# A change to a kernel

A Trainium2 kernel in raw Bass. Each change is traced through the code before it is run; then its result is given, and at the end why.

## The inputs

From the reference program:

~~~python
kernel_name = 'mk_gnn_preln_d4_gnn_r16_e114c2'
~~~

The reference program's inputs, by name, type and shape:

~~~text
x: float32 [6250, 128]
src: int32 [100000]
dst: int32 [100000]
edge_attr_128: float32 [100000, 128]
edge_attr_3: float32 [100000, 3]
edge_weight: float32 [100000]
L0_gnn_W_self: float32 [128, 128]
L0_gnn_W_neigh: float32 [128, 128]
L0_gnn_bias: float32 [128]
L1_gnn_W1: float32 [128, 128]
L1_gnn_b1: float32 [128]
L1_gnn_W2: float32 [128, 128]
L1_gnn_b2: float32 [128]
L1_gnn_W3: float32 [128, 128]
L1_gnn_b3: float32 [128]
L2_gnn_W_agg: float32 [3, 128, 128]
L2_gnn_W_root: float32 [3, 128, 128]
L2_gnn_b: float32 [3, 128]
L3_gnn_W1: float32 [128, 128]
L3_gnn_as1: float32 [128]
L3_gnn_ad1: float32 [128]
L3_gnn_We1: float32 [3, 128]
L3_gnn_ae1: float32 [128]
L3_gnn_b1: float32 [128]
L3_gnn_g1: float32 [128]
L3_gnn_be1: float32 [128]
L3_gnn_W2: float32 [128, 128]
L3_gnn_as2: float32 [128]
L3_gnn_ad2: float32 [128]
L3_gnn_We2: float32 [3, 128]
L3_gnn_ae2: float32 [128]
L3_gnn_b2: float32 [128]
L3_gnn_g2: float32 [128]
L3_gnn_be2: float32 [128]
L3_gnn_W3: float32 [128, 128]
L3_gnn_as3: float32 [128]
L3_gnn_ad3: float32 [128]
L3_gnn_We3: float32 [3, 128]
L3_gnn_ae3: float32 [128]
L3_gnn_b3: float32 [128]
L3_gnn_g3: float32 [128]
L3_gnn_be3: float32 [128]
~~~

## The kernel

This version passes the check below. Parts that the changes do not touch are left out, as marked.

~~~python
from contextlib import ExitStack
import numpy as np
import concourse.bass as bass
from concourse import mybir
ALU = mybir.AluOpType
ACT = mybir.ActivationFunctionType
F32 = mybir.dt.float32
I32 = mybir.dt.int32
BF16 = mybir.dt.bfloat16
AX = mybir.AxisListType
P = 128
N, E, D = 6250, 100000, 128
# ... lines 13 to 20 stand in the diff
HT = 8
BT = 2 * HT
ITERS = ET // BT
# ... lines 24 to 28 left out
ACCW = 6400
# ... lines 30 to 38 left out
K = 8
NG = ET // HT
SG = 34
FG = NG - SG
# ... lines 43 to 49 stand in the diff
PERMS = -(-NT // PERM_BLOCKS)
SAGE = (0, 2, 3, 4)
GAT = (5, 6, 7)
def build(nc, a, out):
    ds = bass.ds
    with ExitStack() as ctx:
        def sb(name, shape, dt=F32):
            return ctx.enter_context(nc.sbuf_tensor(name, shape, dt))
        def sem(name):
            return ctx.enter_context(nc.semaphore(name))
# ... lines 60 to 63 left out
        table = [dram("table0", (NPAD, D)), dram("table1", (NPAD, D))]
# ... lines 65 to 74 left out
        X = sb("X", [P, NT * D])
        H = sb("H", [P, ACCW])
        G = sb("G", [P, NT * D])
        T = sb("T", [P, NT * D])
        acc = sb("acc", [P, ACCW])
# ... lines 80 to 85 left out
        als_bf = sb("als_bf", [P, 3 * NT], BF16)
# ... lines 87 to 96 left out
        ident = sb("ident", [P, P])
        before = sb("before", [P, P])
        ones = sb("ones", [P, P])
        ones_bf = sb("ones_bf", [3, P], BF16)
# ... lines 101 to 107 stand in the diff
        firstpos = sb("firstpos", [P, NT], I32)
        lastpos = sb("lastpos", [P, NT], I32)
        rcount = sb("rcount", [P, NT])
        small = sb("small", [P, 8 * NT])
        nd = sb("nd", [P, NT * 2])
        cols = sb("cols", [P, 64])
# ... lines 114 to 119 left out
        PS = ctx.enter_context(nc.psum_tensor("PS", [P, 8 * 512], F32))
        iota_ps = PS[:, 8 * 512 - D:8 * 512]
        def bank(b, w=512):
            return PS[:, b * 512:b * 512 + w]
        X3 = X[:].rearrange("p (t f) -> p t f", f=D)
        G3 = G[:].rearrange("p (t f) -> p t f", f=D)
        T3 = T[:].rearrange("p (t f) -> p t f", f=D)
# ... lines 127 to 145 stand in the diff
        perm_in = H[:, 2048:2048 + PERM_BLOCKS * D]
# ... lines 147 to 151 left out
        def vec(i):
            return vecs[:, i * D:(i + 1) * D]
        def vec_nodes(i, tiles=NT):
            return vec(i).unsqueeze(1).broadcast_to([P, tiles, D])
        def mat(i):
            return mats[:, i * D:(i + 1) * D]
        VEC = ["L0_gnn_bias", "L1_gnn_b3", "L2_0", "L2_1", "L2_2"]
# ... lines 159 to 171 left out
        gat_a = sb("gat_a", [P, 6])
        V = {n: i for i, n in enumerate(VEC)}
        M = {n: i for i, n in enumerate(MAT)}
        row_matrix = {0: mat(M["ws"]), 1: mat(M["W3"]), 2: mat(M["root0"]), 3: mat(M["root1"]), 4: mat(M["root2"]),
                      5: gat_w[:, 0:D], 6: gat_w[:, D:2 * D], 7: gat_w[:, 2 * D:3 * D]}
        seg_matrix = {0: mat(M["wn"]), 2: mat(M["agg0"]), 3: mat(M["agg1"]),
                      4: mat(M["agg2"]), 5: row_matrix[5], 6: row_matrix[6], 7: row_matrix[7]}
        bias_vec = {0: V["L0_gnn_bias"], 1: V["L1_gnn_b3"], 2: V["L2_0"], 3: V["L2_1"], 4: V["L2_2"],
                    5: V["L3_gnn_b1"], 6: V["L3_gnn_b2"], 7: V["L3_gnn_b3"]}
# ... lines 181 to 192 left out
        def wait(eng, semaphore, count):
            if not isinstance(count, int) or count > 0:
                eng.wait_ge(semaphore, count)
# ... lines 196 to 212 left out
        HALF_PI, NEGC, ASUM, VV, AMEAN, ALLSAME, NOLAST, PENALL, EPSC, TOTAL = 0, 1, 2, 5, 14, 17, 18, 19, 20, 21
        AMN, EDGE, THIRTY = 22, 25, 40
        def col(i, n=1):
            return cols[:, i:i + n]
# ... lines 217 to 225 left out
        attr_pre = G[:, 0:3 * ET]
# ... lines 227 to 233 stand in the diff
        dve = sem("dve")
# ... lines 235 to 257 left out
        perm_turned = sem("perm_turned")
# ... lines 259 to 266 stand in the diff
        p_product = sem("p_product")
        p_done = sem("p_done")
# ... lines 269 to 275 left out
        nodes_ready = sem("nodes_ready")
        nodes_used = sem("nodes_used")
        node_rows = sems("node_rows", NCH)
# ... lines 279 to 299 left out
        prod_stored = sems("prod_stored", 2)
# ... lines 301 to 307 stand in the diff
        attr_space = sem("attr_space")
# ... lines 309 to 336 left out
        carry_scanned = sem("carry_scanned")
# ... lines 338 to 345 stand in the diff
                return (c // 2, True) if c % 2 else (SG + c // 2, False)
# ... lines 347 to 358 left out
            def step(ins, s=own):
                count[s] = count.get(s, 0) + 1
                ins.then_inc(s, 1)
                eng.wait_ge(s, count[s])
# ... lines 363 to 366 left out
        def _(sp):
            sp.wait_ge(pads_set, 1)
            sent = []
            def load(dst, src):
                sp.dma_start(dst, src).then_inc(loads, 16)
                sent.append(1)
# ... lines 373 to 431 left out
            def product_transfers(i):
                for h in range(2):
# ... lines 434 to 437 left out
# ... lines 438 to 451 stand in the diff
# ... lines 452 to 456 left out
                    def take_back(g):
                        sp.wait_ge(*staged_by(l, g))
                        if g >= 2:
# ... lines 460 to 466 stand in the diff
# ... lines 467 to 472 left out
                    sp.dma_start(G[:, ET:3 * ET], at_first.rearrange("(p j) c -> p (j c)", p=P)).then_inc(first_ld, 16)
# ... lines 474 to 479 left out
                    sp.dma_start(at_last.rearrange("(p j) c -> p (j c)", p=P), H[:, 0:2 * ET]).then_inc(last_st, 16)
# ... lines 481 to 483 left out
# ... lines 484 to 496 stand in the diff
                    sp.dma_start(G[:], perm_rows).then_inc(perm_loaded, 16)
# ... lines 498 to 508 left out
# ... lines 509 to 518 stand in the diff
            step(pool.iota(iota_int[:], pattern=[[1, D]], base=0, channel_multiplier=0))
            step(pool.iota(iota_coli[:], pattern=[[0, 1]], base=0, channel_multiplier=1))
            step(pool.memset(ones[:], 1.0))
            step(pool.memset(ident[:], 0.0))
# ... lines 523 to 528 left out
            def at(idx):
                return bass.IndirectOffsetOnAxis(idx, 0)
            for k in range(K):
# ... lines 532 to 577 left out
                if k == 1:
                    for h in range(2):
                        pool.wait_ge(prod_stored[h], 16 * ITERS)
                    for t in range(NT):
                        pool.indirect_dma_start(acc[:, t * D:(t + 1) * D], None, prod_rows, at(lastpos[:, t:t + 1]),
                                                bounds_check=EPAD - 1, oob_is_err=False).then_inc(node_rows[t // CH], 16)
        @block.scalar
        def _(s):
            step = stepper(s, act)
# ... lines 587 to 616 stand in the diff
                for h in range(2):
                    s.wait_ge(added[h], (turn[k] + 1) * (ITERS * HT))
                copy_windows(k, 0)
                for c in range(NCH):
                    if c + 1 < NCH:
                        copy_windows(k, c + 1)
# ... lines 623 to 632 stand in the diff
                    s.wait_ge(perm_turned, m + 1)
# ... lines 634 to 648 stand in the diff
                m1 = i1 * 2 + h1
                if real(i0):
                    s.wait_ge(dist_bc, m0 + 1)
                    wait(s, z_ready[1], m0 - 1)
                    hold(s)
                    nc.scalar.activation(half(rbf, h), banks(h), ACT.Square, bias=col(NEGC)).then_inc(squared, 1)
# ... lines 655 to 666 left out
            def logarithm(n, h, m):
# ... lines 668 to 674 left out
                nc.scalar.activation(half(lnp, h), half(lnp, h), ACT.Ln, bias=1.0).then_inc(ln_done[n], 1)
            def scan_copy(i, h):
                if real(i):
                    s.wait_ge(scan_turned, i * 2 + h + 1)
                    wait(s, prod_stored[h], i * 16)
                    hold(s)
# ... lines 681 to 689 stand in the diff
                if k == 1:
                    s.preload_act_table_set("natural_log_exp_and_others")
                    s.wait_ge(table_stored, 16 * table_parts[1])
# ... lines 693 to 702 left out
                if k in GAT:
# ... lines 704 to 709 left out
                    nc.scalar.activation(Gs[6], Gs[5], ACT.Exp).then_inc(exp_out, 1)
# ... lines 711 to 726 stand in the diff
# ... lines 727 to 729 left out
            tr(PS[:, 0:D], mat(M["ws_raw"]), ident[:])
# ... lines 731 to 736 left out
            for q in range(3):
# ... lines 738 to 740 left out
                for b in range(NB):
                    o = base + (b // 4) * 512 + (b % 4) * TB
                    last = tr(PS[:, o:o + TB], blocks[:, q, b, :], ident[0:TB, 0:TB])
# ... lines 744 to 778 stand in the diff
                    pe.wait_ge(perm_copied, PERMS)
                else:
                    pe.wait_ge(perm_loaded, 16 * (1 + max(0, k - 4)))
# ... lines 782 to 795 stand in the diff
                weigh_ranks(0)
                for c in range(NCH):
# ... lines 798 to 803 stand in the diff
                for j in range(HT):
                    last = mm(counts_ps, lo_digit[:, h, j, :], hi_digit[:, h, j, :], start=(q == 0 and j == 0),
                              stop=(q == NG - 1 and j == HT - 1))
                last.then_inc(counted[h], 1)
# ... lines 808 to 812 left out
            def turn_perms(m):
                pe.wait_ge(perm_made, m + 1)
                wait(pe, perm_copied, m)
                for j in range(min(PERM_BLOCKS, NT - m * PERM_BLOCKS)):
                    last = tr(perm_ps[:, j * D:(j + 1) * D], perm_in[:, j * D:(j + 1) * D], ident[:])
                last.then_inc(perm_turned, 1)
            def edge_pass(k):
                for c in range(NG):
# ... lines 821 to 823 left out
                    wait(pe, added[h], i * HT + turn[k] * (ITERS * HT))
                    for j in range(HT):
# ... lines 826 to 843 stand in the diff
# ... lines 844 to 909 left out
            def attention(l):
# ... lines 911 to 941 left out
                for b in range(NB):
# ... lines 943 to 959 stand in the diff
# ... lines 960 to 972 left out
                else:
                    if k in GAT:
                        attention(k - 5)
                        weighted_pass(k)
# ... lines 977 to 984 stand in the diff
            copy, memset, reduce = nc.vector.tensor_copy, nc.vector.memset, nc.vector.tensor_reduce
            scan, recip = nc.vector.tensor_tensor_scan, nc.vector.reciprocal
            step = stepper(v, dve)
            step(memset(dst_i, N))
# ... lines 989 to 1027 left out
            def in_parts(parts, x):
                step(copy(parts[0], x))
                step(tt(x, x, parts[0], ALU.subtract))
                step(copy(parts[1], x))
                step(tt(x, x, parts[1], ALU.subtract))
                step(copy(parts[2], x))
# ... lines 1034 to 1077 left out
            step(ts(dst_t.bitcast(I32), dst_ti, P - 1, None, ALU.bitwise_and))
            step(copy(lo_t, dst_t.bitcast(I32)))
# ... lines 1080 to 1119 stand in the diff
                h, t = c % 2, c * HT
                tt(onehot[:, h * HT:(h + 1) * HT, :], iota_ps.unsqueeze(1).broadcast_to([P, HT, D]),
                   loc_t[:, t:t + HT].unsqueeze(2).broadcast_to([P, HT, D]), ALU.is_equal).then_inc(onehot_ready[h], 1)
            seg_regs = [v.alloc_register(f"segment{j}") for j in range(HT)]
            def add_group(k, c, t, between=None):
# ... lines 1125 to 1127 left out
                first = [v.snap(r, min_val=0, max_val=ACCW - D) for r in seg_regs]
                v.wait_ge(*multiplied_by(k, c))
                for j in range(HT):
# ... lines 1131 to 1134 left out
                    at = acc[:, ds(first[j], D)]
                    tt(at, at, PS[:, h * 1024 + j * D:h * 1024 + (j + 1) * D], ALU.add).then_inc(added[h], 1)
                    if between:
                        between(j)
            def edge_pass(k):
                for c in range(2):
                    make_onehot(c)
                for c in range(NG):
# ... lines 1143 to 1157 stand in the diff
            def node_digits(q):
                h, t = q % 2, q * HT
                wait(v, counted[h], q // 2)
                step(tt(lo_digit[:, h, :, :], iota_ps.unsqueeze(1).broadcast_to([P, HT, D]),
                        lo_t[:, t:t + HT].unsqueeze(2).broadcast_to([P, HT, D]), ALU.is_equal))
                tt(hi_digit[:, h, :, :], iota_ps[:, 0:NT].unsqueeze(1).broadcast_to([P, HT, NT]),
                   hi_t[:, t:t + HT].unsqueeze(2).broadcast_to([P, HT, NT]), ALU.is_equal).then_inc(count_ready[h], 1)
# ... lines 1165 to 1256 left out
            def product_pass():
# ... lines 1258 to 1263 left out
                        product_slot(i, h)
# ... lines 1265 to 1302 stand in the diff
                n_carry += 1
                r = (lambda x: x[:, ::-1]) if backward else (lambda x: x)
                end = dst[:, 0:1] if backward else dst[:, ET - 1:ET]
# ... lines 1306 to 1320 left out
            def attention(k):
# ... lines 1322 to 1325 left out
                v.wait_ge(table_stored, 16 * table_parts[k])
                node_scalars = PS[:, 2048:2048 + 2 * NT].rearrange("p (t c) -> p t c", c=2)
                step(copy(als_n, node_scalars[:, :, 0]))
                step(copy(ald_n, node_scalars[:, :, 1]))
# ... lines 1330 to 1337 stand in the diff
                    v.wait_ge(lo_bc[h], i + 1 + l * ITERS)
# ... lines 1339 to 1342 left out
                def pick(i, h):
                    at = l * ITERS + i
# ... lines 1345 to 1389 left out
                step(memset(nd3[:, :, 0:1], 0.0))
# ... lines 1391 to 1397 stand in the diff
                v.wait_ge(self_out, l + 1)
# ... lines 1399 to 1446 stand in the diff
                    attention(k)
                zero_acc(k)
                v.wait_ge(table_stored, 16 * table_parts[k])
# ... lines 1450 to 1477 left out
~~~

## The check

Each version is built for the chip and then run in the instruction-level simulator with its race detector on. The run must end, and the outputs must be finite and agree with the reference within bounds. A version can fail by a data race, a semaphore race, a deadlock, NaN or inf, wrong values, a read of memory that it has not written, or a refusal by the build. The simulator fills memory that was never written with NaN and refuses most reads of bytes that still belong to an earlier tile. The race detector takes semaphore waits and drains, with what follows from them, as order. Queue order serves between TensorE's matmuls and transposes, except in the row-tile case below; on another engine it does not order a compute instruction's write after an earlier compute instruction's read, whatever the distance. It also counts as data races, when nothing orders them, two engines on one PSUM bank and 32-partition quadrant, reads included; two matmuls from different row tiles of one tiling mode into one bank and quadrant; and two Pool instructions in which different Q7 cores both read or both write the same 16 partitions, the cores being counted from each operand's start partition. A wait on an engine's compute instruction covers its earlier compute instructions. Most reads of SBUF or PSUM bytes last written under another tensor's name are refused, padding included.

## Change 1, to the kernel above

~~~diff
--- before.py
+++ after.py
@@ -13,8 +13,8 @@
 NT = -(-N // P)
 NPAD = NT * P
 NLAST = N - (NT - 1) * P
-CH = 7
-NCH = NT // CH
+CH = 4
+NCH = -(-NT // CH)
 CW = CH * D
 ET = 784
 EPAD = ET * P
@@ -43,7 +43,7 @@
 GROUP_WORDS = HT * D
 SCATTER_AFTER = 8
 GATHER_LAST_AT = NG - 6
-COUNT_FROM = 15
+COUNT_FROM = 16
 FACTS_AT = COUNT_FROM + NG // 2
 PERM_FROM = FACTS_AT + 4
 PERM_BLOCKS = 4
@@ -101,7 +101,10 @@
         pick_keep = sb("pick_keep", [6, P], BF16)
         pick_start = sb("pick_start", [6, P], BF16)
         rowmask = sb("rowmask", [P, 1])
-        mid = sb("mid", [P, CW])
+        mid = sb("mid", [P, 2 * CW])
+        moments = sb("moments", [P, CH * 6])
+        norm = sb("norm", [P, 2 * NT])
+        bn = sb("bn", [P, 6 * D])
         plocal = sb("plocal", [P, NT])
         count = sb("count", [P, NT])
         rank0_row = sb("rank0_row", [1, NT], I32)
@@ -127,19 +130,36 @@
         H3 = H[:, 0:NT * D].rearrange("p (t f) -> p t f", f=D)
         acc3 = acc[:, 0:NT * D].rearrange("p (t f) -> p t f", f=D)
         stage = onehot[:].rearrange("p a b -> p (a b)")
+        def tiles_of(c):
+            return range(c * CH, min(NT, (c + 1) * CH))
+        def width(c):
+            return len(tiles_of(c)) * D
+        def chunk(buf3, c):
+            return buf3[:, c * CH:c * CH + len(tiles_of(c)), :]
+        def flat(buf, c):
+            return buf[:, c * CW:c * CW + width(c)]
+        def per_node(cols, c):
+            n = len(tiles_of(c))
+            return cols[:, c * CH:c * CH + n].unsqueeze(2).broadcast_to([P, n, D])
+        def as_tiles(ap):
+            return ap.rearrange("p (t f) -> p t f", f=D)
         def by_rank(c):
-            return PS[:, c % 2 * 2048:c % 2 * 2048 + CW]
+            return PS[:, c % 2 * 512:c % 2 * 512 + width(c)]
         def by_rank_stage(c):
-            return stage[:, c % 2 * 1024:c % 2 * 1024 + CW]
+            return stage[:, c % 2 * CW:c % 2 * CW + width(c)]
         def by_node(c):
-            return PS[:, 1024 + c % 2 * 2048:1024 + c % 2 * 2048 + CW]
-        def product_tiles(k, c):
-            if k in SAGE:
-                return range(c * 4, min(NT, c * 4 + 4)), 2048, 2560
-            return range(c * CH, (c + 1) * CH), 0, 1024
-        def product_parts(k):
-            return 13 if k in SAGE else NCH
-        products_before = [sum(product_parts(j) for j in range(k)) for k in range(K)]
+            return PS[:, (2 + c % 2) * 512:(2 + c % 2) * 512 + width(c)]
+        sums_ps, squares_ps = PS[:, 2048:2048 + D], PS[:, 2560:2560 + D]
+        def turned_at(k, c):
+            at = 2048 if k in SAGE else 2560 + c % 2 * 512
+            return PS[:, at:at + width(c)]
+        def product_at(k, c):
+            at = 2560 if k in SAGE else c % 2 * 512
+            return PS[:, at:at + width(c)]
+        def mid_at(c):
+            return mid[:, c % 2 * CW:c % 2 * CW + width(c)]
+        def slack(k):
+            return 0 if k in SAGE else 1
         lo_t, hi_t = G[:, 0:ET], G[:, ET:2 * ET]
         lo_digit = H[:, 0:HT * D].bitcast(BF16).rearrange("p (h a b) -> p h a b", h=2, b=D)
         hi_digit = H[:, HT * D:HT * D + HT * NT].bitcast(BF16).rearrange("p (h a b) -> p h a b", h=2, b=NT)
@@ -227,7 +247,8 @@
         attr_att = acc[:, 0:3 * ET]
         attr3 = attr_att.rearrange("p (j c) -> p j c", c=3)
         als_n, ald_n, self_n, amax_n, exs_n, rden_n = (small[:, i * NT:(i + 1) * NT] for i in range(6))
-        stat0, stat1 = small[:, 6 * NT:7 * NT], small[:, 7 * NT:8 * NT]
+        mean_var = small[:, 6 * NT:8 * NT].rearrange("p (t c) -> p t c", c=2)
+        rstd_n, shift_n = norm[:, 0:NT], norm[:, NT:2 * NT]
         consts = sem("consts")
         pads_set = sem("pads_set")
         loads = sem("loads")
@@ -259,8 +280,7 @@
         perm_copied = sem("perm_copied")
         perm_stored = sem("perm_stored")
         perm_loaded = sem("perm_loaded")
-        h_ready = sem("h_ready")
-        h_chunks = sem("h_chunks")
+        h_chunks = [sem(f"h_chunks{k}") for k in range(K)]
         table_stored = sem("table_stored")
         p_turned = sem("p_turned")
         p_copied = sem("p_copied")
@@ -301,7 +321,8 @@
         ln_in = sem("ln_in")
         ln_out = sem("ln_out")
         var_ready = sem("var_ready")
-        std_ready = sem("std_ready")
+        inverse_ready = sem("inverse_ready")
+        norm_ready = sem("norm_ready")
         sum_in = sem("sum_in")
         squares = sem("squares")
         sum_out = sem("sum_out")
@@ -338,8 +359,7 @@
         carry_cols_out = sem("carry_cols_out")
         out_ready = sem("out_ready")
         out_stored = sem("out_stored")
-        by_chunks = {k: (k - 1) * NCH for k in range(1, K)}
-        table_parts = [1 + k * NCH for k in range(K)]
+        table_parts = [(k + 1) * NCH for k in range(K)]
         turn = {k: k - (k > 1) for k in range(K)}
         def taken(c):
             if c < 2 * SG:
@@ -438,14 +458,15 @@
                     wait(sp, start_bc, i * 2 + h - 1)
                     sp.dma_start(half(cut_row, h), flat_bf[3:9, ds(i * BE + h * HE, HE)]).then_inc(cut_in_row[h], 16)
             def store_chunk(k, c, rows3):
-                sp.dma_start(table[k % 2][c * CH * P:(c + 1) * CH * P, :].rearrange("(t p) f -> p t f", p=P),
-                             rows3[:, c * CH:(c + 1) * CH, :]).then_inc(table_stored, 16)
+                rows_of = slice(tiles_of(c)[0] * P, (tiles_of(c)[-1] + 1) * P)
+                sp.dma_start(table[k % 2][rows_of, :].rearrange("(t p) f -> p t f", p=P), chunk(rows3, c))\
+                    .then_inc(table_stored, 16)
             for k in range(K):
+                for c in range(NCH):
+                    sp.wait_ge(h_chunks[k], c + 1)
+                    store_chunk(k, c, H3)
                 if k in GAT:
                     l = k - 5
-                    for c in range(NCH):
-                        sp.wait_ge(h_chunks, by_chunks[k] + c + 1)
-                        store_chunk(k, c, H3)
                     sp.wait_ge(attr_space, l + 1)
                     sp.dma_start(attr_att[0:P - 1, :], attr_head).then_inc(attr_again, 16)
                     sp.dma_start(attr_att[P - 1:P, 0:3 * SROWS], attr_rest).then_inc(attr_again, 16)
@@ -460,7 +481,7 @@
                             sp.wait_ge(*multiplied_by(k, step_of[g - 2]))
                         sp.dma_start(back[:, g % 2 * GROUP_WORDS:(g % 2 + 1) * GROUP_WORDS],
                                      staged[:, g * GROUP_WORDS:(g + 1) * GROUP_WORDS]).then_inc(back_in[g % 2], 16)
-                    sp.wait_ge(p_copied, products_before[k] + NCH)
+                    sp.wait_ge(p_copied, (k + 1) * NCH)
                     sp.wait_ge(table_stored, 16 * table_parts[k])
                     for g in range(2):
                         take_back(g)
@@ -484,13 +505,7 @@
                     sp.dma_start(G[:], perm_rows).then_inc(perm_loaded, 16)
                     for g in range(SG // 2, SG):
                         take_back(g)
-                elif k in by_chunks:
-                    for c in range(NCH):
-                        sp.wait_ge(h_chunks, by_chunks[k] + c + 1)
-                        store_chunk(k, c, H3)
-                else:
-                    sp.wait_ge(h_ready, 1)
-                    sp.dma_start(table[k % 2].rearrange("(t p) f -> p t f", p=P), H3).then_inc(table_stored, 16)
+                if k == 0:
                     sp.wait_ge(perm_copied, PERMS)
                     sp.dma_start(perm_rows, G[:]).then_inc(perm_stored, 16)
                 if k == 2:
@@ -509,10 +524,11 @@
             for c in range(NCH):
                 sp.wait_ge(out_ready, c + 1)
                 last_tile = min((c + 1) * CH, NT - 1)
-                sp.dma_start(out[c * CH * P:last_tile * P, :].rearrange("(t p) f -> p t f", p=P),
-                             X3[:, c * CH:last_tile, :]).then_inc(out_stored, 16)
+                if last_tile > c * CH:
+                    sp.dma_start(out[c * CH * P:last_tile * P, :].rearrange("(t p) f -> p t f", p=P),
+                                 X3[:, c * CH:last_tile, :]).then_inc(out_stored, 16)
             sp.dma_start(out[(NT - 1) * P:N, :], X3[0:NLAST, NT - 1, :]).then_inc(out_stored, 16)
-            sp.wait_ge(out_stored, 16 * (NCH + 1))
+            sp.wait_ge(out_stored, 16 * NCH)
         @block.gpsimd
         def _(pool):
             step = stepper(pool, consts)
@@ -587,30 +603,40 @@
             s.wait_ge(cut_in, 1)
             step(nc.scalar.activation(w0, w0, ACT.Abs))
             nc.scalar.activation(w1, w0, ACT.Sin, bias=col(HALF_PI), scale=-2.0 * np.pi).then_inc(cut_out, 1)
-            n_sqrt = 0
-            def sqrt(scale, src, dst):
-                nonlocal n_sqrt
-                n_sqrt += 1
-                s.wait_ge(var_ready, n_sqrt)
-                nc.scalar.activation(dst, src, ACT.Sqrt, bias=col(EPSC), scale=scale).then_inc(std_ready, 1)
             def copy_turned(k, c):
-                tiles, at, _ = product_tiles(k, c)
-                w = len(tiles) * D
-                s.wait_ge(p_turned, c + 1 + products_before[k])
-                wait(s, p_product, c + products_before[k])
-                nc.scalar.activation(mid[:, 0:w], PS[:, at:at + w], ACT.Copy).then_inc(p_copied, 1)
-            def chunk_sqrt(c):
-                sqrt(1.0 / D, stat1[:, c * CH:(c + 1) * CH], stat1[:, c * CH:(c + 1) * CH])
+                s.wait_ge(p_turned, c + 1 + k * NCH)
+                wait(s, p_product, c + k * NCH - 1)
+                nc.scalar.activation(mid_at(c), turned_at(k, c), ACT.Copy).then_inc(p_copied, 1)
+            n_inverse = 0
+            def inverse_root(x, scratch, to):
+                nonlocal n_inverse
+                n_inverse += 1
+                s.wait_ge(var_ready, n_inverse)
+                step(nc.scalar.activation(scratch, x, ACT.Ln, bias=col(EPSC)))
+                nc.scalar.activation(to, scratch, ACT.Exp, scale=-0.5).then_inc(inverse_ready, 1)
+            def inverse_deviation(c):
+                w = slice(c * CH, c * CH + len(tiles_of(c)))
+                inverse_root(mean_var[:, w, 1], rstd_n[:, w], rstd_n[:, w])
+            n_norm = 0
+            def normalized_rows(k, c):
+                nonlocal n_norm
+                n_norm += 1
+                s.wait_ge(norm_ready, n_norm)
+                for t in tiles_of(c):
+                    last = nc.scalar.activation(H3[:, t, :], X3[:, t, :], ACT.Relu, bias=shift_n[:, t:t + 1],
+                                                scale=rstd_n[:, t:t + 1])
+                last.then_inc(h_chunks[k], 1)
             rank0 = [s.alloc_register(f"rank0_{j}") for j in range(CH)]
             def copy_windows(k, c):
                 done = turn[k] * NCH
-                s.load(rank0, rank0_row[0:1, c * CH:(c + 1) * CH])
-                first = [s.snap(r, min_val=0, max_val=ACCW - D) for r in rank0]
+                n = len(tiles_of(c))
+                s.load(rank0[0:n], rank0_row[0:1, c * CH:c * CH + n])
+                first = [s.snap(r, min_val=0, max_val=ACCW - D) for r in rank0[0:n]]
                 wait(s, ranks_ready, done + c - 1)
-                for j in range(CH):
+                for j in range(n):
                     last = nc.scalar.activation(rows[:, c % 2 * HT + j, :], acc[:, ds(first[j], D)], ACT.Copy)
                 last.then_inc(windows_copied, 1)
-            def copy_ranks(k, normalized):
+            def copy_ranks(k):
                 done = turn[k] * NCH
                 if k == 0:
                     s.wait_ge(facts_done, 1)
@@ -623,10 +649,22 @@
                     s.wait_ge(ranks_ready, done + c + 1)
                     wait(s, nodes_ready, done + c - 1)
                     nc.scalar.activation(by_rank_stage(c), by_rank(c), ACT.Copy).then_inc(ranks_copied, 1)
-                    if normalized and c > 0:
-                        chunk_sqrt(c - 1)
-                if normalized:
-                    chunk_sqrt(NCH - 1)
+                    after_ranks(k, c - 1)
+                after_ranks(k, NCH - 1)
+                after_ranks(k, NCH)
+                if k in GAT:
+                    inverse_root(bn[:, 3 * D:4 * D], bn[:, 3 * D:4 * D], bn[:, 3 * D:4 * D])
+            def after_ranks(k, c):
+                if k in (0, 4):
+                    normalize(k + 1, c)
+                if k in GAT and 0 <= c < NCH:
+                    s.wait_ge(sum_in, (k - 5) * (NCH + 1) + c + 2)
+                    nc.scalar.activation(flat(G, c), flat(H, c), ACT.Square).then_inc(squares, 1)
+            def normalize(k, c):
+                if 0 <= c < NCH:
+                    inverse_deviation(c)
+                if 1 <= c <= NCH:
+                    normalized_rows(k, c - 1)
             def copy_perms():
                 for m in range(PERMS):
                     w = min(PERM_BLOCKS, NT - m * PERM_BLOCKS) * D
@@ -634,15 +672,16 @@
                     nc.scalar.activation(G[:, m * PERM_BLOCKS * D:m * PERM_BLOCKS * D + w], perm_ps[:, 0:w], ACT.Copy)\
                         .then_inc(perm_copied, 1)
             def softplus_products():
+                copy_turned(1, 0)
                 for c in range(NCH):
-                    copy_turned(1, c)
+                    if c + 1 < NCH:
+                        copy_turned(1, c + 1)
                     s.wait_ge(ln_in, c + 1)
-                    step(nc.scalar.activation(G[:, c * CW:(c + 1) * CW], G[:, c * CW:(c + 1) * CW], ACT.Exp))
-                    nc.scalar.activation(G[:, c * CW:(c + 1) * CW], G[:, c * CW:(c + 1) * CW], ACT.Ln, bias=1.0)\
-                        .then_inc(ln_out, 1)
-                    if c > 0:
-                        chunk_sqrt(c - 1)
-                chunk_sqrt(NCH - 1)
+                    step(nc.scalar.activation(flat(G, c), flat(G, c), ACT.Exp))
+                    nc.scalar.activation(flat(G, c), flat(G, c), ACT.Ln, bias=1.0).then_inc(ln_out, 1)
+                    normalize(2, c - 1)
+                normalize(2, NCH - 1)
+                normalize(2, NCH)
             def product_slot(i, h):
                 i0, m0 = i + 1, (i + 1) * 2 + h
                 i1, h1 = (i + 1, 0) if h else (i, 1)
@@ -681,9 +720,10 @@
                     nc.scalar.activation(half(scan_rows, h), banks(2 + h), ACT.Copy).then_inc(scan_copied, 1)
             for k in range(K):
                 if k == 0:
-                    sqrt(1.0 / D, stat1, stat1)
+                    for c in range(NCH + 1):
+                        normalize(0, c)
                 if k != 1:
-                    for c in range(product_parts(k)):
+                    for c in range(NCH):
                         copy_turned(k, c)
                 if k == 0:
                     copy_perms()
@@ -711,16 +751,11 @@
                 if k == 1:
                     softplus_products()
                 if k in SAGE:
-                    copy_ranks(k, k in (0, 4))
+                    copy_ranks(k)
                 if k in GAT:
                     s.wait_ge(self_in, k - 4)
                     nc.scalar.activation(exs_n, exs_n, ACT.Exp).then_inc(self_out, 1)
-                    copy_ranks(k, False)
-                    for c in range(NCH):
-                        s.wait_ge(sum_in, (2 * (k - 5) + 1) * NCH + c + 1)
-                        nc.scalar.activation(G[:, c * CW:(c + 1) * CW], H[:, c * CW:(c + 1) * CW], ACT.Square)\
-                            .then_inc(squares, 1)
-                    sqrt(1.0 / N, acc[:, 2 * D:3 * D], acc[:, 3 * D:4 * D])
+                    copy_ranks(k)
         @block.tensor
         def _(pe):
             mm, tr = nc.tensor.matmul, nc.tensor.transpose
@@ -744,35 +779,30 @@
                 last.then_inc(tiles_turned, 1)
             def turn_rows(k, c):
                 rows3 = acc3 if k == 1 else H3
-                tiles, at, _ = product_tiles(k, c)
-                if k == 0:
-                    pe.wait_ge(h_ready, 1)
-                elif k == 1:
-                    pe.wait_ge(node_rows[c], CH * 16)
+                if k == 1:
+                    pe.wait_ge(node_rows[c], len(tiles_of(c)) * 16)
                 else:
-                    pe.wait_ge(h_chunks, by_chunks[k] + tiles[-1] // CH + 1)
-                wait(pe, p_copied, c + products_before[k])
-                for j, t in enumerate(tiles):
-                    last = tr(PS[:, at + j * D:at + (j + 1) * D], rows3[:, t, :], ident[:])
+                    pe.wait_ge(h_chunks[k], c + 1)
+                wait(pe, p_copied, c + k * NCH - slack(k))
+                for j, t in enumerate(tiles_of(c)):
+                    last = tr(turned_at(k, c)[:, j * D:(j + 1) * D], rows3[:, t, :], ident[:])
                 last.then_inc(p_turned, 1)
             def multiply_rows(k, c):
-                tiles, _, at = product_tiles(k, c)
-                pe.wait_ge(p_copied, c + 1 + products_before[k])
-                wait(pe, p_done, c + products_before[k])
-                for j, t in enumerate(tiles):
-                    o = at + j * D
-                    last = mm(PS[:, o:o + D], mid[:, j * D:(j + 1) * D], row_matrix[k], start=True, stop=True)
+                pe.wait_ge(p_copied, c + 1 + k * NCH)
+                wait(pe, p_done, c + k * NCH - slack(k))
+                for j, t in enumerate(tiles_of(c)):
+                    row = mid_at(c)[:, j * D:(j + 1) * D]
+                    last = mm(product_at(k, c)[:, j * D:(j + 1) * D], row, row_matrix[k], start=True, stop=True)
                     if k in GAT:
-                        o = 2048 + t * 2
-                        last = mm(PS[:, o:o + 2], mid[:, j * D:(j + 1) * D], gat_a[:, 2 * (k - 5):2 * (k - 4)],
+                        last = mm(PS[:, 2048 + 2 * t:2048 + 2 * t + 2], row, gat_a[:, 2 * (k - 5):2 * (k - 4)],
                                   start=True, stop=True)
                 last.then_inc(p_product, 1)
             def rows_product(k):
                 turn_rows(k, 0)
                 for c in range(NCH):
-                    multiply_rows(k, c)
                     if c + 1 < NCH:
                         turn_rows(k, c + 1)
+                    multiply_rows(k, c)
             def to_nodes(k):
                 done = turn[k] * NCH
                 if k == 0:
@@ -782,14 +812,14 @@
                 def weigh_ranks(c):
                     pe.wait_ge(windows_copied, done + c + 1)
                     wait(pe, ranks_copied, done + c - 1)
-                    for j in range(CH):
+                    for j in range(len(tiles_of(c))):
                         last = mm(by_rank(c)[:, j * D:(j + 1) * D], rows[:, c % 2 * HT + j, :], seg_matrix[k],
                                   start=True, stop=True)
                     last.then_inc(ranks_ready, 1)
                 def move_ranks(c):
                     pe.wait_ge(ranks_copied, done + c + 1)
                     wait(pe, nodes_used, done + c - 1)
-                    for j in range(CH):
+                    for j in range(len(tiles_of(c))):
                         last = mm(by_node(c)[:, j * D:(j + 1) * D], G3[:, c * CH + j, :],
                                   by_rank_stage(c)[:, j * D:(j + 1) * D], start=True, stop=True)
                     last.then_inc(nodes_ready, 1)
@@ -798,6 +828,28 @@
                     if c + 1 < NCH:
                         weigh_ranks(c + 1)
                     move_ranks(c)
+                    if k in GAT:
+                        if c == 0:
+                            first_sum(k - 5)
+                        if c > 1:
+                            statistics(k - 5, c - 2)
+                if k in GAT:
+                    statistics(k - 5, NCH - 2)
+                    statistics(k - 5, NCH - 1)
+            def first_sum(l):
+                pe.wait_ge(sum_in, l * (NCH + 1) + 1)
+                for t in tiles_of(0):
+                    last = mm(sums_ps, ones[:], H3[:, t, :], start=(t == 0), stop=(t == CH - 1))
+                last.then_inc(sum_out, 1)
+            def statistics(l, c):
+                pe.wait_ge(sum_in, l * (NCH + 1) + c + 2)
+                for t in tiles_of(c):
+                    mm(sums_ps, ones[:], H3[:, t, :], start=(t == 0), stop=(t == NT - 1))
+                pe.wait_ge(squares, l * NCH + c + 1)
+                for t in tiles_of(c):
+                    last = mm(squares_ps, ones[:], G3[:, t, :], start=(t == 0), stop=(t == NT - 1))
+                if c == NCH - 1:
+                    last.then_inc(sum_out, 1)
             def count_nodes(q):
                 h = q % 2
                 pe.wait_ge(count_ready[h], q // 2 + 1)
@@ -826,18 +878,18 @@
                         o, r = h * 1024 + j * D, h * HT + j
                         last = mm(PS[:, o:o + D], rows[:, r, :], onehot[:, r, :], start=True, stop=True)
                     last.then_inc(multiplied[h], 1)
-                    if 1 <= c <= product_parts(k):
+                    if 1 <= c <= NCH:
                         multiply_rows(k, c - 1)
-                    if c < product_parts(k):
+                    if c < NCH:
                         turn_rows(k, c)
                     if k == 0:
-                        if COUNT_FROM <= c < FACTS_AT:
+                        if COUNT_FROM < c <= FACTS_AT:
                             for q in range(2):
-                                count_nodes(2 * (c - COUNT_FROM) + q)
-                        if c == FACTS_AT:
+                                count_nodes(2 * (c - 1 - COUNT_FROM) + q)
+                        if c == FACTS_AT + 2:
                             sum_facts()
-                        if PERM_FROM <= c < PERM_FROM + PERMS:
-                            turn_perms(c - PERM_FROM)
+                        if PERM_FROM < c <= PERM_FROM + PERMS:
+                            turn_perms(c - 1 - PERM_FROM)
             def weighted_pass(k):
                 for c in range(NG):
                     g, is_staged = taken(c)
@@ -943,17 +995,6 @@
                     o = 2048 + (b // 4) * 512 + (b % 4) * TB
                     last = tr(PS[:, o:o + TB], turned[:, b * P:(b + 1) * P], ident[0:TB, 0:TB])
                 last.then_inc(ex_turned, 1)
-            def statistics(l):
-                for n in range(2):
-                    for c in range(NCH):
-                        if n == 0:
-                            pe.wait_ge(sum_in, 2 * l * NCH + c + 1)
-                        else:
-                            pe.wait_ge(squares, l * NCH + c + 1)
-                        for t in range(c * CH, (c + 1) * CH):
-                            last = mm(PS[:, 0:D], ones[:], (G3 if n else H3)[:, t, :],
-                                      start=(t == 0), stop=(t == NT - 1))
-                    last.then_inc(sum_out, 1)
             for k in range(K):
                 if k in GAT:
                     rows_product(k)
@@ -977,8 +1018,6 @@
                     else:
                         edge_pass(k)
                 to_nodes(k)
-                if k in GAT:
-                    statistics(k - 5)
         @block.vector
         def _(v):
             tt, ts, stt = nc.vector.tensor_tensor, nc.vector.tensor_scalar, nc.vector.scalar_tensor_tensor
@@ -1080,40 +1119,35 @@
             step(ts(dst_t.bitcast(I32), dst_ti, 7, None, ALU.arith_shift_right))
             step(copy(hi_t, dst_t.bitcast(I32)))
             step(copy(iota_ps, iota_row[:]), tiles_ready)
-            def layer_input(k):
-                step(reduce(stat0, X3, AX.X, ALU.add))
-                step(ts(stat0, stat0, -1.0 / D, None, ALU.mult))
-                step(tt(H3, X3, stat0.unsqueeze(2).broadcast_to([P, NT, D]), ALU.add))
-                sq = acc[:, 0:NT * D]
-                step(tt(sq, H[:, 0:NT * D], H[:, 0:NT * D], ALU.mult))
-                reduce(stat1, sq.rearrange("p (t f) -> p t f", f=D), AX.X, ALU.add).then_inc(var_ready, 1)
-                v.wait_ge(std_ready, vars_done(1))
-                step(recip(stat1, stat1))
-                step(stt(H3, H3, 0.0, stat1.unsqueeze(2).broadcast_to([P, NT, D]), ALU.max, ALU.mult), h_ready)
-            def normalize(x, scratch, mean, var, h):
-                tiles = [P, CH, D]
-                step(reduce(mean, x, AX.X, ALU.add))
-                step(ts(mean, mean, -1.0 / D, None, ALU.mult))
-                step(tt(h, x, mean.unsqueeze(2).broadcast_to(tiles), ALU.add))
-                step(tt(scratch, h, h, ALU.mult))
-                reduce(var, scratch, AX.X, ALU.add).then_inc(var_ready, 1)
-                v.wait_ge(std_ready, vars_done(1))
-                step(recip(var, var))
-                step(stt(h, h, 0.0, var.unsqueeze(2).broadcast_to(tiles), ALU.max, ALU.mult), h_chunks)
+            def row_moments(c):
+                six = moments[:].rearrange("p (t q) -> p t q", q=6)
+                for j, t in enumerate(tiles_of(c)):
+                    last = nc.vector.bn_stats(six[:, j, :], X3[:, t, :])
+                step(last)
+                for j, t in enumerate(tiles_of(c)):
+                    last = nc.vector.bn_aggr(mean_var[:, t, :], six[:, j, :])
+                step(last, var_ready)
+            n_inverse = 0
+            def inverse_taken():
+                nonlocal n_inverse
+                n_inverse += 1
+                v.wait_ge(inverse_ready, n_inverse)
+            def shift_rows(c):
+                w = slice(c * CH, c * CH + len(tiles_of(c)))
+                inverse_taken()
+                step(stt(shift_n[:, w], mean_var[:, w, 0], -1.0, rstd_n[:, w], ALU.mult, ALU.mult), norm_ready)
+            def normalize(c):
+                if c < NCH:
+                    row_moments(c)
+                if c > 0:
+                    shift_rows(c - 1)
             def take_product(k, c):
-                tiles, _, at = product_tiles(k, c)
-                v.wait_ge(p_product, c + 1 + products_before[k])
-                to = T3[:, tiles[0]:tiles[-1] + 1, :]
-                of = PS[:, at:at + len(tiles) * D].rearrange("p (t f) -> p t f", f=D)
+                v.wait_ge(p_product, c + 1 + k * NCH)
+                to, of = chunk(T3, c), as_tiles(product_at(k, c))
                 if k in GAT:
                     copy(to, of).then_inc(p_done, 1)
                 else:
-                    tt(to, of, vec_nodes(bias_vec[k], len(tiles)), ALU.add).then_inc(p_done, 1)
-            n_vars = 0
-            def vars_done(n):
-                nonlocal n_vars
-                n_vars += n
-                return n_vars
+                    tt(to, of, vec_nodes(bias_vec[k], len(tiles_of(c))), ALU.add).then_inc(p_done, 1)
             def zero_acc(k):
                 step(memset(acc[:], 1.0 if k == 1 else 0.0))
             def make_onehot(c):
@@ -1143,15 +1177,15 @@
                     add_group(k, c, c * HT)
                     if c + 2 < NG:
                         make_onehot(c + 2)
-                    if 1 <= c <= product_parts(k):
+                    if 1 <= c <= NCH:
                         take_product(k, c - 1)
                     if k == 0:
                         if COUNT_FROM <= c < FACTS_AT:
                             for q in range(2):
                                 node_digits(2 * (c - COUNT_FROM) + q)
-                        if c == FACTS_AT:
+                        if c == FACTS_AT + 1:
                             node_counts()
-                        if c == FACTS_AT + 2:
+                        if c == FACTS_AT + 3:
                             node_facts()
                         if PERM_FROM <= c < PERM_FROM + PERMS:
                             make_perms(c - PERM_FROM)
@@ -1265,38 +1299,38 @@
                 for i in (ITERS - 2, ITERS - 1):
                     for h in range(2):
                         product_slot(i, h)
-            def chunk(buf3, c):
-                return buf3[:, c * CH:(c + 1) * CH, :]
             def mean_layer(k):
-                v.wait_ge(p_done, products_before[k] + product_parts(k))
-                for c in range(NCH):
+                v.wait_ge(p_done, (k + 1) * NCH)
+                for c in range(NCH + 1):
+                    if c == NCH:
+                        if k in (0, 4):
+                            normalize(c)
+                        break
                     g, t, x = chunk(H3, c), chunk(T3, c), chunk(X3, c)
-                    w = slice(c * CH, (c + 1) * CH)
                     v.wait_ge(nodes_ready, turn[k] * NCH + c + 1)
-                    step(tt(g, by_node(c).rearrange("p (t f) -> p t f", f=D),
-                            rcount[:, w].unsqueeze(2).broadcast_to([P, CH, D]), ALU.mult), nodes_used)
+                    step(tt(g, as_tiles(by_node(c)), per_node(rcount, c), ALU.mult), nodes_used)
                     step(tt(g, g, t, ALU.add))
                     if k == 0:
                         step(stt(x, g, 0.0, x, ALU.max, ALU.add))
+                        normalize(c)
                     elif k == 4:
                         step(tt(x, g, x, ALU.add))
+                        normalize(c)
                     else:
-                        step(ts(g, g, 0.0, None, ALU.max), h_chunks)
-                    if k in (0, 4):
-                        normalize(x, t, stat0[:, w], stat1[:, w], g)
+                        step(ts(g, g, 0.0, None, ALU.max), h_chunks[k + 1])
             def product_layer():
                 for c in range(NCH + 1):
                     if c < NCH:
                         take_product(1, c)
-                        v.wait_ge(p_done, c + 1 + products_before[1])
+                        v.wait_ge(p_done, c + 1 + NCH)
                         ts(chunk(G3, c), chunk(T3, c), 30.0, None, ALU.min).then_inc(ln_in, 1)
                     if c > 0:
                         t, x, g = chunk(T3, c - 1), chunk(X3, c - 1), chunk(G3, c - 1)
-                        w = slice((c - 1) * CH, c * CH)
                         v.wait_ge(ln_out, c)
                         step(tt(t, t, g, ALU.max))
                         step(stt(x, t, -LN2, x, ALU.add, ALU.add))
-                        normalize(x, g, stat0[:, w], stat1[:, w], chunk(H3, c - 1))
+                        normalize(c - 1)
+                normalize(NCH)
             n_carry = 0
             def linked_scan(dst, d0, d1, ops, whole, start, backward=False):
                 nonlocal n_carry
@@ -1330,8 +1364,8 @@
                 step(tt(self_n, als_n, ald_n, ALU.add))
                 step(ts(self_n, self_n, col(AMEAN + l), None, ALU.add))
                 step(stt(self_n, self_n, 0.2, self_n, ALU.mult, ALU.max))
-                step(copy(stat0, als_n))
-                in_parts([als_bf[:, q * NT:(q + 1) * NT] for q in range(3)], stat0)
+                step(copy(rstd_n, als_n))
+                in_parts([als_bf[:, q * NT:(q + 1) * NT] for q in range(3)], rstd_n)
                 step(copy(nd3[:, :, 0], ald_n))
                 step(copy(nd3[:, :, 1], self_n), first_in)
                 def make_lo(i, h):
@@ -1391,7 +1425,7 @@
                 step(memset(nd3[:, :, 1:2], -HUGE), last_fill)
             def self_weights(k):
                 l = k - 5
-                v.wait_ge(p_done, products_before[k] + product_parts(k))
+                v.wait_ge(p_done, (k + 1) * NCH)
                 v.wait_ge(last_ga, 16 * NT * (l + 1))
                 step(tt(amax_n, nd3[:, :, 1], self_n, ALU.max))
                 step(tt(exs_n, self_n, amax_n, ALU.subtract), self_in)
@@ -1399,48 +1433,61 @@
                 step(tt(rden_n, nd3[:, :, 0], exs_n, ALU.add))
                 step(ts(rden_n, rden_n, 1e-16, None, ALU.add))
                 step(recip(rden_n, rden_n))
+                step(tt(exs_n, exs_n, rden_n, ALU.mult))
                 step(tt(T3, T3, exs_n.unsqueeze(2).broadcast_to([P, NT, D]), ALU.mult))
+                step(tt(T3, T3, vec_nodes(bias_vec[k]), ALU.add))
             def attention_layer(k):
                 l = k - 5
-                for c in range(NCH):
+                minus_first, mean, square, scale, shift = (bn[:, i * D:(i + 1) * D] for i in range(5))
+                lastt = H3[:, NT - 1, :]
+                def outputs(c):
                     g = chunk(H3, c)
                     v.wait_ge(nodes_ready, turn[k] * NCH + c + 1)
-                    step(tt(g, by_node(c).rearrange("p (t f) -> p t f", f=D), chunk(T3, c), ALU.add), nodes_used)
-                    step(tt(g, g, rden_n[:, c * CH:(c + 1) * CH].unsqueeze(2).broadcast_to([P, CH, D]), ALU.mult))
-                    step(tt(g, g, vec_nodes(bias_vec[k], CH), ALU.add))
-                    lastt = H3[:, NT - 1, :]
+                    step(tt(g, as_tiles(by_node(c)), per_node(rden_n, c), ALU.mult), nodes_used)
+                    step(tt(g, g, chunk(T3, c), ALU.add))
+                    ins = stt(g, g, 0.01, g, ALU.mult, ALU.max)
+                    step(ins, sum_in) if c == 0 else step(ins)
+                def centred(c):
+                    g = chunk(H3, c)
+                    ins = tt(g, g, minus_first.unsqueeze(1).broadcast_to([P, len(tiles_of(c)), D]), ALU.add)
                     if c < NCH - 1:
-                        step(stt(chunk(H3, c), g, 0.01, g, ALU.mult, ALU.max), sum_in)
+                        step(ins, sum_in)
                     else:
-                        step(stt(chunk(H3, c), g, 0.01, g, ALU.mult, ALU.max))
+                        step(ins)
                         step(ts(lastt, lastt, rowmask[:], None, ALU.mult), sum_in)
-                nm, s1, sd = (acc[:, i * D:(i + 1) * D] for i in (1, 2, 3))
+                outputs(0)
+                outputs(1)
                 v.wait_ge(sum_out, 2 * l + 1)
-                step(ts(nm, PS[:, 0:D], -1.0 / N, None, ALU.mult))
-                for c in range(NCH):
-                    h = chunk(H3, c)
-                    if c < NCH - 1:
-                        step(tt(h, h, nm.unsqueeze(1).broadcast_to([P, CH, D]), ALU.add), sum_in)
-                    else:
-                        step(tt(h, h, nm.unsqueeze(1).broadcast_to([P, CH, D]), ALU.add))
-                        step(ts(lastt, lastt, rowmask[:], None, ALU.mult), sum_in)
+                step(ts(minus_first, sums_ps, -1.0 / (CH * P), None, ALU.mult))
+                centred(0)
+                centred(1)
+                for c in range(2, NCH):
+                    outputs(c)
+                    centred(c)
                 v.wait_ge(sum_out, 2 * l + 2)
-                step(copy(s1, PS[:, 0:D]), var_ready)
-                v.wait_ge(std_ready, vars_done(1))
-                step(recip(sd, sd))
-                step(tt(sd, sd, vec(V[f"L3_gnn_g{l + 1}"]), ALU.mult))
+                step(ts(mean, sums_ps, 1.0 / N, None, ALU.mult))
+                step(ts(scale, squares_ps, 1.0 / N, None, ALU.mult))
+                step(tt(square, mean, mean, ALU.mult))
+                step(tt(scale, scale, square, ALU.subtract), var_ready)
+                inverse_taken()
+                step(tt(scale, scale, vec(V[f"L3_gnn_g{l + 1}"]), ALU.mult))
+                step(tt(mean, mean, scale, ALU.mult))
+                step(tt(shift, vec(V[f"L3_gnn_be{l + 1}"]), mean, ALU.subtract))
                 for c in range(NCH):
                     h, x = chunk(H3, c), chunk(X3, c)
-                    step(tt(h, h, sd.unsqueeze(1).broadcast_to([P, CH, D]), ALU.mult))
+                    wide_as = [P, len(tiles_of(c)), D]
+                    step(tt(h, h, scale.unsqueeze(1).broadcast_to(wide_as), ALU.mult))
+                    ins = tt(h, h, shift.unsqueeze(1).broadcast_to(wide_as), ALU.add)
                     if k < K - 1:
-                        step(tt(h, h, vec_nodes(V[f"L3_gnn_be{l + 1}"], CH), ALU.add), h_chunks)
+                        step(ins, h_chunks[k + 1])
                     else:
-                        step(tt(h, h, vec_nodes(V[f"L3_gnn_be{l + 1}"], CH), ALU.add))
+                        step(ins)
                         step(tt(x, x, h, ALU.add), out_ready)
             v.wait_ge(seg0_loaded, 16)
             for k in range(K):
                 if k == 0:
-                    layer_input(k)
+                    for c in range(NCH + 1):
+                        normalize(c)
                 if k == 2:
                     step(copy(iota_ps, iota_row[:]))
                 if k in GAT:
~~~

### Trace

1. Hunks in order.
   - CH 7→4, NCH 7→13 (last chunk one tile), CW 512. COUNT_FROM 16, so FACTS_AT 65, PERM_FROM 69.
   - `mid` doubles its slots to 2×512 columns. `moments`, `norm` and `bn` are new SBUF names.
   - PSUM: by_rank in banks 0/1, by_node in 2/3, sums in 4, squares in 5. SAGE products use 4 (turned) and 5 (product). Other layers use 5/6 and 0/1.
   - `stat0/stat1` become `mean_var`, `rstd_n`, `shift_n`. `h_ready` and one `h_chunks` become eight semaphores. `std_ready` becomes `inverse_ready` and `norm_ready`.
   - sp: every layer stores 13 chunks, and output stores change.
   - Scalar: Ln/Exp inverse root, Relu rows, squares moved into copy_ranks.
   - PE: slack, turn before multiply, counting one step later, statistics inside to_nodes.
   - Vector: bn_stats/bn_aggr, shift, new attention_layer algebra.

2. Space. Growth per partition is 512 + 96 + 392 + 3072 = 4072 bytes. X, G, T, H and acc hold about 126 KB. Other allocations are left out, so no total can be formed. Semaphores printed grow by 7, and `node_rows` by 6. The printed lines show no shortage.

3. Layer norm at k=0. Vector `normalize(c)`: `bn_stats` of 4 tiles, `step(last)`, `bn_aggr`, `step(last, var_ready)`, then `shift_rows(c-1)`. Scalar waits var_ready 1, writes Ln then Exp into rstd_n 0:4, and raises inverse_ready. Its next call waits var_ready 2, which vector reaches before its first inverse wait, so no cycle forms. shift 0 raises norm_ready 1; scalar then writes H3 tiles 0-3. Trip c=13: vector does shift 12, scalar rows 12. h_chunks[0] reaches 13.
   Value: relu(rstd·x − mean·rstd) equals the old max(x−mean, 0)/std, as bn_aggr gives a variance already divided by D.

4. Can scalar's new H write, or a rewrite of `moments` or `rstd_n`, be unordered? Vector steps after bn_aggr before the next bn_stats. Scalar's H write follows `s.wait_ge(norm_ready, n_norm)`, from the engine that formerly wrote H itself, so what vector had awaited carries over. A later rewrite of rstd_n follows vector's `v.wait_ge(table_stored, 16 * table_parts[k])`, which needs every h_chunks[k]. Reads of the old scale are therefore complete.

5. Table stores. table_parts[0] = 13, [7] = 104, and sp issues 13 stores per layer. Rows for c=12 are 6144:6272, a single tile. The next layer's increments cannot fill an earlier wait, since its rows come from engines behind that wait. Outputs: c=12 gives last_tile 48, equal to c·CH, so it is skipped; 12 + 1 stores match `16 * NCH`.

6. Edge pass k=0. PE turns c in 0..12 and multiplies c−1 at 1..13; vector takes at 1..13. Digits overwrite H from c=16, after p_product 13 has been taken, and after the table wait that covers the DMA reads of H.
   Counting: vector c=16 makes pair 0, PE c=17 counts it. At vector c, `wait(v, counted[h], q // 2)` needs c−16 counts, which PE finishes at its step c from digits made at c−1. Last: vector 64, PE 65, pair 48. node_counts at 66, sum_facts at 67, node_facts at 68. make_perms 69..81, turn_perms 70..82, all below 98. No cycle.

7. Product slots. For GAT, turn c waits p_copied c + 13k − 1, so chunk c−2 has left the bank of the same parity; the product and mid waits do likewise. At a layer's start chunk 0 shares parity with the previous layer's chunk 12, and the slack leaves that one uncounted. Is it ordered? `pe.wait_ge(h_chunks[k], c + 1)` comes from work behind all p_done of the earlier layer. For k=1 the `node_rows` wait stands behind the product pass. mid's old reader is earlier on PE than the turn awaited by `p_turned`, so it is covered. SAGE has slack 0 with single banks, so each waits for chunk c−1.

8. Softplus, k=1. Scalar copies 0, then c+1 before `ln_in` c+1. PE turns c+1 before multiplying c; that turn needs only chunk c−1 copied. Vector's trip c takes product c, then waits ln_out c and normalizes c−1. Scalar's `normalize(2, c-1)` waits a moment vector makes in trip c, after the ln_out already given. The tail is served by `normalize(NCH)`.

9. mean_layer, k=0 or 4. Scalar at c copies windows c+1 and ranks c, then asks var_ready of chunk c−1. That needs move_ranks(c−1), whose predecessor weigh(c) has its windows. rows(c−2) need shift(c−2), made inside vector's normalize(c−1). The end trips, after_ranks 12 and 13, match vector's normalize 12 and 13.

10. GAT statistics. sum_in per layer: 1 for outputs(0), 13 for centred, 14 = NCH+1, as the waits use. PE c=0: move(0), then first_sum waits sum_in 1, which outputs(0) gives after nodes_ready 1. Scalar c=1 waits sum_in 2: centred(0) needs outputs(1), hence move(1), hence weigh(2) with windows 2; scalar copied those and ranks 1 before waiting. PE c=2: statistics(0) needs squares 1, already reachable. The last two statistics wait for scalar's after_ranks 11 and 12. No cycle.

11. Square overwrites G, where the permutation sits. Does move_ranks still read chunk c? `s.wait_ge(sum_in, ...)` for chunk c follows centred(c), after nodes_ready c+1, so PE has finished G3 tiles of c; later chunks are other bytes. Bank 4: vector steps `minus_first` from sums_ps before centred(0), whose sum_in PE awaits before restarting it. The Trainium skill's PSUM page says a `first_mm` clears bits of its whole bank; sums and squares lie in different banks, so neither open group loses its bits.

12. Algebra. Mean of centred values over N, E[x²] − mean², rsqrt by Ln/Exp with EPSC, scale·gain, shift = beta − mean·scale: the shift cancels. The first 512 nodes are real, so dividing by CH·P is right; the pad tile is masked before both sums. Self term: T·exs/rden + bias, plus aggregate·rden, equals the old form.

13. Weighing. The riskiest new access is scalar's write of squares into G during to_nodes, closed by the sum_in chain through nodes_ready; next is the parity reuse at layer starts, closed by h_chunks[k]. Left-out lines (banks of counts_ps and attention, remaining SBUF) leave some doubt. The forecast is a pass.

Verdict before the run: it passes the check (chance of passing: 77 in 100).

### Result

The version passed the check.

## Why change 1 passed

A near version failed with a data race:

~~~text
PsumBankConflict: PSUM bank conflict (core 0): DVE READ(PS) and the earlier PE WRITE(PS) both use PSUM bank 2, partitions 0-31, and nothing orders them: the earlier instruction is PE instruction #7437 and engine DVE is only synchronized with PE instructions through #7429.
Prior Instruction I-32842 :  PE Matmult out=[dt.float32@PS_set+1408:[[4096, 128], [1, 128]]] in=[dt.float32@ident_set:[[128, 128], [1, 128]], dt.float32@H_set+896:[[6400, 128], [1, 128]]] start_tensor_calc=True stop_tensor_calc=True is_transpose=True tile_size=(128, 128) tile_position=(0, 0)  update:S[p_turned]++1
[cut]
~~~

From that version to this one:

~~~diff
--- before.py
+++ after.py
@@ -152,8 +152,8 @@
         sums_ps, squares_ps = PS[:, 2048:2048 + D], PS[:, 2560:2560 + D]
         def turned_at(k, c):
-            at = 2048 if k in SAGE else c % 2 * 1024
+            at = 2048 if k in SAGE else 2560 + c % 2 * 512
             return PS[:, at:at + width(c)]
         def product_at(k, c):
-            at = 2560 if k in SAGE else c % 2 * 1024 + 512
+            at = 2560 if k in SAGE else c % 2 * 512
             return PS[:, at:at + width(c)]
         def mid_at(c):
~~~

Most fragile is the passage from layer 4 to layer 5. In `mean_layer(4)`, normalizing runs chunk by chunk, so `h_chunks[5]` can reach 2 long before the vector engine has read `by_node(12)`, which is in bank 2. After `move_ranks(12)`, PE can go straight on to `turn_rows(5, 0)` and `turn_rows(5, 1)`; no wait there covers `nodes_used` for chunk 12.

The line that keeps this right is `at = 2048 if k in SAGE else 2560 + c % 2 * 512`: the turns fall in banks 5 and 6, away from `by_node`. Products fall in banks 0 and 1; `move_ranks(12)` has already waited for `ranks_copied` there.

The near version's `c % 2 * 1024` put turn 1 in bank 2. Its message fits: output offset 1408 = 1024 + 3·128 and input 896 = 7·128 are tile 7 of chunk 1. DVE knows PE through #7429, likely the one matmul of `move_ranks(12)`; two turns of four transposes then end at #7437. The message prints no DVE instruction, so that reader is likely the `nodes_used` step of chunk 12.

The rule, from the check and the PSUM skill page: two engines on one bank and quadrant need an order.

On a chip. No chip run of this version is shown, and a pass in the simulator leaves that open.

The trace in hindsight. The forecast was right. No step's conclusion proves false here, though step 12's "T·exs/rden" should read T·exs·rden: `recip(rden_n, rden_n)` has already run when `exs_n` is multiplied by `rden_n`. Step 7 decided most of it: its chunk parity and `p_done` counts hold for the slack-1 layers. It compared turned and product slots only with their own earlier chunks, however, never with `by_node(12)` still being read as layer 5 starts. Step 13's "closed by h_chunks[k]" does not reach that reader: `h_chunks[5]` at 2 needs only trip 2 of `mean_layer(4)`. What closes it is the placement in banks 5/6 and 0/1, which step 1 listed without using. The pass settles the doubts left open in steps 2 and 13 over SBUF space and the banks on left-out lines, for the check only.

To carry over. When PSUM slots are re-laid and readiness is signalled per chunk, list for each layer boundary the banks that the next layer's first writes touch, and find the wait or disjoint bank that separates them from the previous layer's last chunk reader.
